# A change to a kernel

A Trainium2 kernel in raw Bass. Each change is traced through the code before it is run; then its result is given, and at the end why.

## The inputs

The reference program's inputs, by name, type and shape:

~~~text
x: float32 [2, 256, 512]
ctx_4096: float32 [2, 512, 512]
L0_attn_Wq: float32 [512, 512]
L0_attn_Wk: float32 [512, 128]
L0_attn_Wv: float32 [512, 128]
L0_attn_Wo: float32 [512, 512]
L0_xattn_Wq: float32 [512, 512]
L0_xattn_bq: float32 [512]
L0_xattn_Wk: float32 [512, 512]
L0_xattn_bk: float32 [512]
L0_ffn_w_gate: float32 [1376, 512]
L0_ffn_w_up: float32 [1376, 512]
L0_ffn_w_down: float32 [512, 1376]
~~~

## The kernel

This version passes the check below. Parts that the changes do not touch are left out, as marked.

~~~python
from contextlib import ExitStack
import numpy as np
import concourse.bass as bass
from concourse import mybir
F32 = mybir.dt.float32
F32R = mybir.dt.float32r
F16 = mybir.dt.float16
BF16 = mybir.dt.bfloat16
ALU = mybir.AluOpType
ACT = mybir.ActivationFunctionType
AX = mybir.AxisListType
P = 128
B, T, D = 2, 256, 512
TT = B * T // P
KD = D // P
HEADS, KV, DH = 32, 8, 16
GROUP = HEADS // KV
NG = B * KV
CTX = 512
PT = CTX // P
INNER = 1376
IT = 11
LAST = INNER - (IT - 1) * P
QK = (HEADS + KV) * DH
QKV = QK + KV * DH
WARM_UP = 3
MASKED = -1.0e30
EPS = 1e-5
ROUND = 1.5 * 2.0 ** 23
INTER_SCALE = 1.0 / 16
def inner_rows(it):
    return P if it < IT - 1 else LAST
def decoder_layer(nc, x_d, ctx_d, ctxT_d, wqkv_d, wo_d, xwq_d, xwk_d, bq_d, bk_d,
                  gate_d, up_d, down_d, ident_d, mask_d, rope_d, out_d):
    stack = ExitStack()
    with stack:
        def sb(name, shape, dt=F32, where=stack):
            return where.enter_context(nc.sbuf_tensor(name, shape, dt))
        def sb_twice(name, shape, where=stack):
            first = ExitStack()
            plain = sb(name, shape, F32, first)
            first.close()
            return plain, sb(name + "_r", shape, F32R, where)
        def sem(name):
            return stack.enter_context(nc.semaphore(name))
# ... lines 46 to 48 left out
        wqkv = sb("wqkv", [P, KD, QKV])
        wo, wo_r = sb_twice("wo", [P, KD, D])
        xwq, xwq_r = sb_twice("xwq", [P, KD, D])
        xwk, xwk_r = sb_twice("xwk", [P, KD, D])
        amat = sb("amat", [P, KD, D])
        gate_q = sb("gate_q", [P, KD, INNER], BF16)
        up_q = sb("up_q", [P, KD, INNER], BF16)
        ident = sb("ident", [P, P])
        identb = sb("identb", [P, P], BF16)
        maskb = sb("maskb", [P, P], BF16)
        maskf = sb("maskf", [P, P])
        rope = sb("rope", [P, 2, 2, DH])
        roped = sb("roped", [P, 2, QK])
        rope_tmp = sb("rope_tmp", [P, QK])
        ubc = sb("ubc", [P, D])
        bqk = sb("bqk", [P, 2, KD])
        bkbc = sb("bkbc", [P, KD, P])
        bqbc = sb("bqbc", [P, KD, P])
        dotp = sb("dotp", [P, 1])
        cvec = sb("cvec", [P, KD + 1])
        vaug = sb("vaug", [P, TT, KV, 2 * DH])
        stat = sb("stat", [P, 2, 6])
        mv = sb("mv", [P, 2, 2])
        veps = sb("veps", [P, 2])
        rstd = sb("rstd", [P, 2])
        neghalf = sb("neghalf", [P, 1])
        ones = sb("ones", [P, P])
        neground = sb("neground", [P, 1])
        mx = sb("mx", [P, 2, 2, GROUP])
        mT = sb("mT", [2 * GROUP, 2, P], F32R)
        oT = sb("oT", [P, 2, T])
        rden = sb("rden", [P, 2, 2, GROUP])
        part = sb("part", [P, 3, 5])
        tot = sb("tot", [P, 3])
        scl = sb("scl", [P, 3])
        inv = sb("inv", [P, 3])
        out_scale = sb("out_scale", [P, 2])
        xr = sb("xr", [P, TT])
        xmx = sb("xmx", [P, TT])
        xnb = sb("xnb", [P, TT])
        xsum = sb("xsum", [P, TT])
        xrs = sb("xrs", [P, TT])
        ctx_tok = [sb("ctx_tok0", [P, 2, D]), None]
        ctx_cols = roped[:, :, :].rearrange("p a b -> p (a b)")[:, 0:KD * T].rearrange("p (k q) -> p k q", k=KD)
        ctx_cols1 = [xwk_r[:, :, 0:T], xwk_r[:, :, T:2 * T]]
        down_q = wqkv[:, :, :].rearrange("p a b -> p (a b)").bitcast(BF16)[:, 0:IT * D]
# ... lines 95 to 132 left out
        ps = stack.enter_context(nc.psum_tensor("ps", [P, 8, D], F32))
        x_in = [sem(f"x_in{t}") for t in range(TT)]
        ident_in = sem("ident_in")
# ... lines 136 to 142 left out
        dot_ready, c_ready, neground_set = sem("dot_ready"), sem("c_ready"), sem("neground_set")
# ... lines 144 to 165 left out
        def bank(n, width=D):
            return ps[:, n, 0:width]
        TILE_BANK = (0, 5, 6, 7)
        def qkv_bank(t):
            return ps[:, (1, 3, 3)[t]:(3, 5, 5)[t], :].rearrange("p a b -> p (a b)")
        NST = 5
        def st_bank(s):
            return 5 + s % 3
        ACT_STACKS, DVE_STACKS = (0, 2, 4, 5, 6, 7, 8, 9), (1, 3)
        def st_evacuated(eng, s):
            if s >= 2 * NST:
                wait_side_read(eng, "st", s)
                return
            if s in ACT_STACKS:
                eng.wait_ge(stT_act, ACT_STACKS.index(s) + 1)
            else:
                eng.wait_ge(stT_dve, DVE_STACKS.index(s) + 1)
        def st_target(s):
            t, n = divmod(s, NST)
            if n < KV // 2:
                return qsT[t // 2][:, 4 * n:4 * n + 4, (t % 2) * P:(t % 2 + 1) * P]
            return ksT[:, 0:4, t * P:(t + 1) * P]
        def group(i):
            b, g = divmod(i, KV)
            return b, g, g // 2, 64 * (g % 2)
        def chunks(w):
            if w < 2:
                return [(P, k * INNER, INNER) for k in range(KD)]
            quarter = (IT - 1) * D // 4
            return [(P, k * quarter, quarter) for k in range(4)] + [(LAST, (IT - 1) * D, D)]
        def tern_target(w):
            return [gate_q[:, :, :].rearrange("p a b -> p (a b)"),
                    up_q[:, :, :].rearrange("p a b -> p (a b)"), down_q][w]
        CH = [0, 4, 8, 13]
        POOL_CHUNKS = [(0, 0), (0, 1), (1, 1)]
        DVE_CHUNKS = [(w, c) for w in range(3) for c in range(len(chunks(w))) if (w, c) not in POOL_CHUNKS]
        def wait_whole(eng, w, c):
            if (w, c) in POOL_CHUNKS:
                eng.wait_ge(pool_whole, POOL_CHUNKS.index((w, c)) + 1)
            else:
                eng.wait_ge(dve_whole, DVE_CHUNKS.index((w, c)) + 1)
        def norm_no(layer, t):
            return t if layer == 0 else TT + 4 * (t // 2) + 2 * (layer - 1) + t % 2
        BESIDE = [
            ([("abs", 0, 1)], [], [("pq", 3), ("abs", 0, 2)]),
            ([("rot", 3, 0)], [("st", 10), ("abs", 0, 3)], [("part", 0), ("pk", 3), ("hi", 3, 0)]),
            ([("rot", 3, 1)], [("st", 11), ("hi", 3, 1), ("lo", 3, 0)], [("a", 0, 0), ("whole", 0, 0)]),
            ([("lo", 3, 1), ("st", 12)], [("st", 13)],
             [("a", 0, 1), ("whole", 0, 1), ("tern", 0, 0), ("whole", 0, 2)]),
            ([("st", 14)], [("st", 15)], [("a", 1, 0), ("tern", 0, 1), ("whole", 0, 3)]),
            ([("st", 16)], [("st", 17), ("tern", 0, 2)], [("a", 1, 1), ("tern", 0, 3)]),
            ([("st", 18)], [("st", 19)], [("a", 2, 0)]),
            ([("abs", 1, 0)], [], [("a", 2, 1), ("abs", 1, 1)]),
            ([("abs", 1, 2)], [], [("a", 3, 0), ("abs", 1, 3)]),
            ([], [], [("part", 1), ("u", 0)]),
            ([], [], [("u", 1)]),
            ([("whole", 1, 0), ("whole", 1, 1), ("tern", 1, 0)], [("cc", 0)], [("c", 0), ("whole", 1, 2)]),
            ([("cc", 1), ("tern", 1, 1)], [], [("wo", 0), ("whole", 1, 3), ("tern", 1, 2)]),
            ([("wo", 1), ("tern", 1, 3)], [], [("n2", 0), ("a", 3, 1)]),
            ([("xT", 1, 0), ("n2", 1), ("high", "wo", 0)],
             [("xT", 1, 1)], [("c", 1), ("low", "wo", 0), ("high", "wo", 1), ("abs", 2, 0)]),
            ([("g", 0, 0), ("low", "wo", 1), ("high", "wo", 2), ("abs", 2, 1)], [],
             [("g", 0, 1), ("low", "wo", 2), ("high", "wo", 3), ("low", "wo", 3), ("abs", 2, 2), ("abs", 2, 3),
              ("abs", 2, 4)]),
            ([("xs", 0), ("part", 2)], [], [("xs", 1)]),
            ([("xpT", 0), ("whole", 2, 0)], [], [("xpT", 1), ("xo", 0), ("whole", 2, 1), ("tern", 2, 0)]),
            ([("n3", 0), ("xo", 1), ("tern", 2, 1)], [], [("xT", 2, 0)]),
            ([("n3", 1), ("hl", 0), ("cc", 2)], [],
             [("xT", 2, 1), ("hl", 1), ("whole", 2, 2), ("whole", 2, 3), ("whole", 2, 4), ("tern", 2, 2)]),
        ]
        AFTER = [("cc", 3), ("tern", 2, 3), ("wo", 2), ("tern", 2, 4), ("ffn", 0), ("n2", 2), ("wo", 3), ("ffn", 1),
                 ("xT", 1, 2), ("n2", 3), ("ffn", 2), ("high", "ctxT", 0), ("xT", 1, 3), ("high", "ctxT", 1),
                 ("low", "ctxT", 0), ("ffn", 3), ("low", "ctxT", 1), ("high", "ctxT", 2), ("high", "ctxT", 3),
                 ("g", 1, 0), ("low", "ctxT", 2), ("low", "ctxT", 3), ("high", "ctx", 0), ("high", "ctx", 1),
                 ("g", 1, 1), ("low", "ctx", 0), ("ffn", 4), ("high", "ctx", 2), ("high", "ctx", 3),
                 ("xs", 2), ("low", "ctx", 1), ("low", "ctx", 2), ("xs", 3), ("low", "ctx", 3), ("xpT", 2),
                 ("ffn", 5), ("xpT", 3), ("xo", 2), ("ffn", 6),
                 ("n3", 2), ("xo", 3), ("xT", 2, 2), ("hl", 2), ("ffn", 7), ("ffn", 8), ("n3", 3), ("ffn", 9),
                 ("xT", 2, 3), ("hl", 3)] + [("ffn", n) for n in range(10, 2 * IT + 2)]
        COLUMN_AT = {2: ("sum", 0), 10: ("sum", 1), 11: ("dot",), 17: ("sum", 2)}
        EARLY = 3
        ST_ON_ACT = (10, 11, 13, 15, 17, 19)
        UP_LOADS, CTX_LOAD, DOWN_LOADS = {4: (0, 1), 5: (2, 3)}, 8, {11: (0, 1), 12: (2, 3)}
        COLUMNS = sorted(COLUMN_AT)
        def column():
            return ps[:, 2, T:T + 1]
        def column_no(piece):
            return [COLUMN_AT[n] for n in COLUMNS].index(piece) + 1
        def beside(it, slot):
            return BESIDE[it][slot]
        in_bank = ("pq", "pk", "u", "st", "a", "c", "cc", "wo", "xT", "g", "xs", "xpT", "xo")
        SIDE_BANKS = (6, 7, 0, 1)
        side_at, used = {}, [0] * len(SIDE_BANKS)
        def take_banks(pieces, turns):
            for n, piece in enumerate([p for p in pieces if p[0] in in_bank]):
                s = turns[n % len(turns)]
                side_at[piece] = (s, used[s])
                used[s] += 1
# ... lines 264 to 267 left out
        proj_place = up_q[:, :, :].rearrange("p a b -> p (a b)").bitcast(F32)[:, 0:QK]
        def side_bank(*piece):
            return ps[:, SIDE_BANKS[side_at[piece][0]], :]
        def wait_side(eng, *piece):
            s, n = side_at[piece]
            eng.wait_ge(side_full[s], n + 1)
        def wait_side_read(eng, *piece):
            s, n = side_at[piece]
            eng.wait_ge(side_read[s], n + 1)
        split = {"wo": (wo, xwq_r, wo_r), "ctxT": (ctxT[1], ctxT1_hi, ctxT1_r), "ctx": (ctx_n[1], ctx1_hi, ctx_n1_r)}
        SPLITS = [p[1:] for p in [q for step in BESIDE for slot in step for q in slot] + AFTER if p[0] == "high"]
        EVACUATED = [p for p in [q for step in BESIDE for slot in step for q in slot] + AFTER
                     if p in (("cc", 2), ("cc", 3), ("g", 1, 0), ("g", 1, 1), ("xpT", 2), ("xpT", 3))]
        def wait_split(eng, name):
            eng.wait_ge(split_lo, 1 + max(n for n, s in enumerate(SPLITS) if s[0] == name))
        def low_part(name):
            return split[name][2]
        def side_done(*piece):
            return side_read[side_at[piece][0]]
        def whole(eng, unit, w, c):
            if ((w, c) in POOL_CHUNKS) != (unit is nc.gpsimd):
                return
            eng.wait_ge(inv_ready, w + 1)
            rows, at, n = chunks(w)[c]
            v = raw[0:rows, at:at + n]
            unit.tensor_scalar(v, v, inv[0:rows, w:w + 1], ROUND, ALU.mult, ALU.add
                               ).then_inc(pool_whole if unit is nc.gpsimd else dve_whole, 1)
        block = stack.enter_context(nc.Block())
        @block.sync
        def _(sp):
            def load_x(t):
                b, q = divmod(t, 2)
                sp.dma_start(x[:, t, :], x_d[b, q * P:(q + 1) * P, :]).then_inc(x_in[t], 16)
            load_x(0)
            sp.dma_start(ident[:, :], ident_d).then_inc(ident_in, 16)
            for k in range(KD):
                sp.dma_start(wqkv[:, k, :], wqkv_d[k * P:(k + 1) * P, :]).then_inc(wqkv_in[k], 16)
                if k < 2:
                    load_x(1 + k)
            load_x(3)
            sp.dma_start(xwq[:, :, :], xwq_d.rearrange("(k p) n -> p k n", p=P)).then_inc(xw_in, 16)
            sp.dma_start(xwk[:, :, :], xwk_d.rearrange("(k p) n -> p k n", p=P)).then_inc(xw_in, 16)
            raw_k = raw[:, 0:KD * INNER].rearrange("p (k n) -> p k n", k=KD)
            sp.dma_start(raw_k, gate_d.rearrange("(k p) n -> p k n", p=P)).then_inc(raw_in, 16)
            sp.dma_start(wo[:, :, :], wo_d.rearrange("(k p) n -> p k n", p=P)).then_inc(wo_in, 16)
            def load_context(b):
                sp.dma_start(ctxT[b][:, :, :], ctxT_d[b].rearrange("(k p) n -> p k n", p=P)
                             ).then_inc(ctxT_in[b], 16)
                sp.dma_start(ctx_n[b][:, :, :], ctx_d[b].rearrange("(k p) n -> p k n", p=P)
                             ).then_inc(ctx_in[b], 16)
            def place_maxima(i):
                b, g, gp, base = group(i)
                sp.wait_ge(m_sb, i + 1)
                sp.wait_ge(smax_ps, i + 1)
                for q in range(2):
                    sp.dma_start(qsT[b][base:base + 1, 4 * gp:4 * gp + 4, q * P:(q + 1) * P].bitcast(F32),
                                 mT[GROUP * q:GROUP * q + GROUP, i % 2, :].bitcast(F32)
                                 ).then_inc(m_placed[i % 2], 16)
            for i in range(NG):
                place_maxima(i)
                if i == CTX_LOAD:
                    for n in range(2 * NST, TT * NST):
                        wait_side(sp, "st", n)
                    load_context(0)
                if i in UP_LOADS:
# ... lines 333 to 354 left out
        def _(pool):
# ... lines 356 to 359 left out
            def root(n):
                pool.wait_ge(var_ready, n + 1)
                nc.gpsimd.tensor_tensor(rstd[:, n % 2:n % 2 + 1], veps[:, n % 2:n % 2 + 1],
                                        neghalf[:, :], ALU.pow).then_inc(rstd_ready, 1)
# ... lines 364 to 371 left out
            pool.wait_ge(const_in, 16 * 4)
            pool.wait_ge(ident_in, 16)
            nc.gpsimd.tensor_copy(identb[:, :], ident[:, :]).then_inc(bkbc_set, 1)
            nc.gpsimd.tensor_copy(maskb[:, :], maskf[:, :]).then_inc(bkbc_set, 1)
            nc.gpsimd.tensor_copy(bqbc[:, :, :], bqk[:, 0, :].unsqueeze(2).broadcast_to([P, KD, P])
# ... lines 377 to 379 left out
            def side(pieces):
                for piece in pieces:
                    if piece[0] == "whole":
                        whole(pool, nc.gpsimd, *piece[1:])
                    if piece[0] in ("wo", "xo"):
                        root(norm_no(1 if piece[0] == "wo" else 2, piece[1]))
# ... lines 386 to 399 left out
        def _(act):
# ... lines 401 to 404 left out
            def tile_T(t):
                act.wait_ge(xnT_ps, t + 1)
                nc.scalar.copy(xnT[:, :, t * P:(t + 1) * P],
                               bank(TILE_BANK[t]).rearrange("p (k q) -> p k q", k=KD)).then_inc(xnT_sb, 1)
# ... lines 409 to 424 left out
            def stacks(lo, hi):
                for s in range(lo, hi):
                    if s in ACT_STACKS:
                        act.wait_ge(stT_ps, s + 1)
                        nc.scalar.copy(st_target(s), bank(st_bank(s)).rearrange("p (a q) -> p a q", a=4)
                                       ).then_inc(stT_act, 1)
            def sum_abs(w, c):
                rows, at, n = chunks(w)[c]
                if c == 0:
                    act.wait_ge(raw_in, 16 * [1, 1 + KD, 2 + 2 * KD][w])
                    if w == 1:
                        act.wait_ge(rope_read, 2 * TT)
                nc.scalar.activation(tern_target(w)[0:rows, at:at + n], raw[0:rows, at:at + n], ACT.Abs,
                                     accum_out=part[0:rows, w, c:c + 1]).then_inc(abs_done, 1)
            def ternary(w, c):
                rows, at, n = chunks(w)[c]
                wait_whole(act, w, c)
                act.wait_ge(abs_done, CH[w + 1])
                act.wait_ge(neground_set, 1)
                nc.scalar.activation(tern_target(w)[0:rows, at:at + n], raw[0:rows, at:at + n], ACT.Sign,
                                     bias=neground[0:rows, :]).then_inc(tern_ready, 1)
            def xattn_prob(t):
                act.wait_ge(xnb_ready, t + 1)
                if t >= 2:
                    wait_side(act, "xpT", t - 2)
                nc.scalar.activation(xprob[:, t % 2, :], side_bank("xs", t), ACT.Exp, bias=xnb[:, t:t + 1],
                                     scale=D ** -0.5, accum_out=xsum[:, t:t + 1]).then_inc(side_done("xs", t), 1)
            def ffn_gate(n):
                it = n % IT
                r = inner_rows(it)
                act.wait_ge(gate_ps, n + 1)
                if n >= 2:
                    act.wait_ge(inter_ready, n - 1)
                nc.scalar.mul(gate_s[0:r, n % 2, :], ps[0:r, 0 + n % 2, 0:T], INTER_SCALE).then_inc(gate_sb, 1)
            def ffn_high(n):
                r = inner_rows(n % IT)
                act.wait_ge(inter_ready, n + 1)
                if n >= 3:
                    act.wait_ge(down_ps, 2 * (n - 2))
                nc.scalar.copy(in_hi[0:r, n % 3, :], inter[0:r, n % 2, :]).then_inc(in_hi_ready, 1)
            def side(pieces):
                for piece in pieces:
                    kind, arg = piece[0], piece[1:]
                    if kind == "high":
                        name, k = arg
                        if name == "wo":
                            wait_side(act, "wo", 1)
                            wait_side(act, "a", KD - 1, 1)
                            wait_side(act, "u", 1)
                        else:
                            act.wait_ge(ctxT_in[1] if name == "ctxT" else ctx_in[1], 16)
                        nc.scalar.copy(split[name][1][:, k, :], split[name][0][:, k, :]).then_inc(split_hi, 1)
                    if kind in ("a", "cc", "g", "xpT"):
                        wait_side(act, *piece)
                    if kind == "a":
                        m, half = arg
                        nc.scalar.copy(amat[:, m, half * T:(half + 1) * T], side_bank(*piece)[:, 0:T]
                                       ).then_inc(side_done(*piece), 1)
                    elif kind == "pq":
                        wait_side(act, *piece)
                        nc.scalar.copy(proj_place[:, 0:D], side_bank(*piece)).then_inc(side_done(*piece), 1)
                    elif kind == "pk":
                        wait_side(act, *piece)
                        nc.scalar.copy(vaug[:, arg[0], :, 0:DH], side_bank(*piece)[:, KV * DH:2 * KV * DH].rearrange(
                            "p (h d) -> p h d", h=KV)).then_inc(v_act, 1)
                        nc.scalar.copy(proj_place[:, D:QK], side_bank(*piece)[:, 0:KV * DH]
                                       ).then_inc(side_done(*piece), 1)
                    elif kind == "u":
                        wait_side(act, *piece)
                        cols = slice(arg[0] * T, (arg[0] + 1) * T)
                        nc.scalar.copy(ubc[:, cols], side_bank(*piece)[:, 0:T]).then_inc(side_done(*piece), 1)
                    elif kind == "hi":
                        heads_high(*arg)
                    elif kind == "st" and arg[0] in ST_ON_ACT:
                        wait_side(act, *piece)
                        nc.scalar.copy(st_target(arg[0]), side_bank(*piece).rearrange("p (a q) -> p a q", a=4)
                                       ).then_inc(side_done(*piece), 1)
                    elif kind == "abs":
                        sum_abs(*arg)
                    elif kind == "tern":
                        ternary(*arg)
                    elif piece in EVACUATED:
                        if kind == "cc":
                            if arg[0] == 2:
                                wait_side(act, "a", KD - 1, 1)
                                wait_side(act, "c", 1)
                            ins = nc.scalar.copy(ctx_cols1[0][:, :, arg[0] % 2 * P:(arg[0] % 2 + 1) * P],
                                                 side_bank(*piece).rearrange("p (k q) -> p k q", k=KD))
                        elif kind == "xpT":
                            ins = nc.scalar.copy(xprobT_hi[:, arg[0] % 2, :, :],
                                                 side_bank(*piece).rearrange("p (k q) -> p k q", k=PT))
                        else:
                            for j in range(2):
                                m = 2 * arg[1] + j
                                ins = nc.scalar.activation(gT1_hi[:, m, :], side_bank(*piece)[:, j * T:(j + 1) * T],
                                                           ACT.Identity, bias=cvec[:, m:m + 1])
                        ins.then_inc(evacuated_hi, 1)
                    elif kind == "cc":
                        nc.scalar.copy(ctx_cols[:, :, arg[0] % 2 * P:(arg[0] % 2 + 1) * P],
                                       side_bank(*piece).rearrange("p (k q) -> p k q", k=KD)
                                       ).then_inc(side_done(*piece), 1)
                    elif kind == "xT":
                        layer, t = arg
                        wait_side(act, *piece)
                        src = side_bank(*piece).rearrange("p (k q) -> p k q", k=KD)
                        if layer == 1:
                            nc.scalar.copy(xnT[:, :, t * P:(t + 1) * P], src).then_inc(side_done(*piece), 1)
                        else:
                            nc.scalar.copy(h_hi[:, :, t * P:(t + 1) * P], src).then_inc(hT_hi, 1)
                    elif kind == "g":
                        b, half = arg
                        for j in range(2):
                            m = 2 * half + j
                            ins = nc.scalar.activation(gT0[:, m, :],
                                                       side_bank(*piece)[:, j * T:(j + 1) * T],
                                                       ACT.Identity, bias=cvec[:, m:m + 1])
                        ins.then_inc(side_done(*piece), 1)
                    elif kind == "xs":
# ... lines 543 to 584 left out
        def _(dve):
            steps = [0]
            def link(ins):
                steps[0] += 1
                ins.then_inc(dve_step, 1)
                dve.wait_ge(dve_step, steps[0])
            def tile_of(n):
                return n if n < TT else 2 * ((n - TT) // 4) + n % 2
            def stats(n):
                s = n % 2
                link(nc.vector.bn_stats(stat[:, s, :], x[:, tile_of(n), :]))
                link(nc.vector.bn_aggr(mv[:, s, :], stat[:, s, :]))
                if n >= 2:
                    dve.wait_ge(rstd_ready, n - 1)
                nc.vector.tensor_scalar(veps[:, s:s + 1], mv[:, s, 1:2], EPS, None, ALU.add).then_inc(var_ready, 1)
            def normalise(n, transposed):
                s = n % 2
                dve.wait_ge(rstd_ready, n + 1)
                transposed()
                nc.vector.tensor_scalar(xn[:, s, :], x[:, tile_of(n), :], mv[:, s, 0:1], rstd[:, s:s + 1],
                                        ALU.subtract, ALU.mult).then_inc(xn_ready, 1)
            def rotate(t, e):
                lo, hi = (0, HEADS) if e == 0 else (HEADS, HEADS + KV)
                nh = hi - lo
                if t < EARLY:
                    dve.wait_ge(qkv_ps, 2 * t + e + 1)
                    src = qkv_bank(t)[:, lo * DH:]
                else:
                    name = ("pq" if e == 0 else "pk", t)
                    wait_side_read(dve, *name)
                    src = proj_place[:, lo * DH:hi * DH]
                if t >= 2:
                    dve.wait_ge(hi_ready, 2 * (t - 2) + e + 1)
                to = roped[:, t % 2, lo * DH:hi * DH]
                tmp = rope_tmp[:, lo * DH:hi * DH]
                halves = src[:, 0:nh * DH].rearrange("p (h e d) -> p h e d", e=2, d=DH // 2)
                cos = rope[:, t % 2, 0, :].unsqueeze(1).broadcast_to([P, nh, DH])
                nc.vector.tensor_tensor(to.rearrange("p (h d) -> p h d", d=DH),
                                        src[:, 0:nh * DH].rearrange("p (h d) -> p h d", d=DH), cos, ALU.mult)
                if e == 1 and t < EARLY:
                    nc.vector.tensor_copy(vaug[:, t, :, 0:DH], src[:, nh * DH:nh * DH + KV * DH].rearrange(
                        "p (h d) -> p h d", h=KV)).then_inc(v_sb, 1)
                for half in range(2):
                    sin = rope[:, t % 2, 1, half * 8:half * 8 + 8].unsqueeze(1).broadcast_to([P, nh, DH // 2])
                    ins = nc.vector.tensor_tensor(tmp.rearrange("p (h e d) -> p h e d", e=2, d=DH // 2)[:, :, half, :],
                                                  halves[:, :, 1 - half, :], sin, ALU.mult)
                ins.then_inc(rope_read, 1)
                dve.wait_ge(rope_read, 2 * t + e + 1)
                nc.vector.tensor_tensor(to, to, tmp, ALU.add).then_inc(roped_ready, 1)
            def heads_low(t, e):
                dve.wait_ge(hi_ready, 2 * t + e + 1)
                r = roped[:, t % 2, :].rearrange("p (h d) -> p h d", d=DH)
                s = stk[:, t % 2, :, :, :]
                w = s.bitcast(F32R)
                if e == 0:
                    nc.vector.tensor_tensor(w[:, 0:HEADS, 3, :], r[:, 0:HEADS, :], s[:, 0:HEADS, 1, :],
                                            ALU.subtract).then_inc(lo_ready, 1)
                else:
                    nc.vector.tensor_tensor(w[:, HEADS:, 2, :], r[:, HEADS:, :], s[:, HEADS:, 1, :],
                                            ALU.subtract).then_inc(lo_ready, 1)
            def stacks():
                for s in DVE_STACKS:
                    dve.wait_ge(stT_ps, s + 1)
                    nc.vector.tensor_copy(st_target(s), bank(st_bank(s)).rearrange("p (a q) -> p a q", a=4)
                                          ).then_inc(stT_dve, 1)
            link(nc.vector.memset(part[:, :, :], 0.0))
            for t in range(TT):
                dve.wait_ge(x_in[t], 16)
                stats(t)
                normalise(t, lambda: t >= 2 and dve.wait_ge(xnT_ps, t - 1))
            dve.wait_ge(const_in, 16 * 4)
            for t in range(2):
                rotate(t, 0)
                rotate(t, 1)
                if t == 1:
                    stacks()
                heads_low(t, 0)
                heads_low(t, 1)
            nc.vector.tensor_tensor_reduce(stat[:, 0, 0:KD], bqk[:, 0, :], bqk[:, 1, :], 1.0, 0.0,
                                           ALU.mult, ALU.add, dotp[:, :]).then_inc(dot_ready, 1)
            rotate(2, 0)
            rotate(2, 1)
            heads_low(2, 0)
            heads_low(2, 1)
            def scale_of(w):
                nc.vector.tensor_scalar(scl[:, w:w + 1], column(), 1.0 / (D * INNER), None,
                                        ALU.mult).then_inc(column_read, 1)
                dve.wait_ge(column_read, column_no(("sum", w)))
                link(nc.vector.tensor_scalar(tot[:, w:w + 1], scl[:, w:w + 1], EPS, None, ALU.add))
                nc.vector.reciprocal(inv[:, w:w + 1], tot[:, w:w + 1]).then_inc(inv_ready, 1)
            def sum_parts(w):
                dve.wait_ge(abs_done, CH[w + 1])
                nc.vector.tensor_reduce(tot[:, w:w + 1], part[:, w, :], AX.X, ALU.add).then_inc(tot_ready, 1)
            def add_self(t):
                wait_side(dve, "wo", t)
                nc.vector.tensor_tensor(x[:, t, :], x[:, t, :], side_bank("wo", t), ALU.add
                                        ).then_inc(side_done("wo", t), 1)
                wait_side_read(dve, "wo", t)
                stats(norm_no(1, t))
            def before(layer, t):
                n = norm_no(layer, t) - 2
                if n >= TT:
                    wait_side(dve, "xT", 1 + (n - TT) % 4 // 2, tile_of(n))
                else:
                    dve.wait_ge(xnT_ps, n + 1)
            def cross_input(t):
                normalise(norm_no(1, t), lambda: before(1, t))
                wait_side_read(dve, "u", 1)
                dve.wait_ge(column_read, column_no(("dot",)))
                dve.wait_ge(xn_ready, norm_no(1, t) + 1)
                link(nc.vector.tensor_tensor_reduce(rope_tmp[:, 0:D], xn[:, norm_no(1, t) % 2, :], ubc[:, :], 1.0,
                                                    0.0, ALU.mult, ALU.add, xr[:, t:t + 1]))
                link(nc.vector.tensor_tensor(xr[:, t:t + 1], xr[:, t:t + 1], cvec[:, KD:KD + 1], ALU.add))
            def x_bias(t):
                c = slice(t, t + 1)
                wait_side(dve, "xs", t)
                link(nc.vector.tensor_reduce(xmx[:, c], side_bank("xs", t), AX.X, ALU.max))
                link(nc.vector.tensor_tensor(xmx[:, c], xmx[:, c], xr[:, c], ALU.add))
                link(nc.vector.tensor_tensor(xnb[:, c], xr[:, c], xmx[:, c], ALU.subtract))
                nc.vector.tensor_scalar(xnb[:, c], xnb[:, c], D ** -0.5, None, ALU.mult).then_inc(xnb_ready, 1)
            def add_cross(t):
                wait_side_read(dve, "xs", t)
                link(nc.vector.reciprocal(xrs[:, t:t + 1], xsum[:, t:t + 1]))
                wait_side(dve, "xo", t)
                nc.vector.scalar_tensor_tensor(out=x[:, t, :], in0=side_bank("xo", t), scalar=xrs[:, t:t + 1],
                                               in1=x[:, t, :], op0=ALU.mult, op1=ALU.add
                                               ).then_inc(side_done("xo", t), 1)
                wait_side_read(dve, "xo", t)
                stats(norm_no(2, t))
            def h_low(t):
                dve.wait_ge(hT_hi, t + 1)
                nc.vector.tensor_tensor(h_lo[:, :, t * P:(t + 1) * P],
                                        side_bank("xT", 2, t).rearrange("p (k q) -> p k q", k=KD),
                                        h_hi[:, :, t * P:(t + 1) * P], ALU.subtract
                                        ).then_inc(side_done("xT", 2, t), 1)
            def ffn(n):
                if n < B * IT:
# ... lines 722 to 740 left out
            def low_parts(piece):
# ... lines 742 to 755 left out
                else:
                    ins = nc.vector.tensor_tensor(xprobT_lo[:, arg[0] % 2, :, :],
                                                  side_bank(*piece).rearrange("p (k q) -> p k q", k=PT),
                                                  xprobT_hi[:, arg[0] % 2, :, :].bitcast(F32), ALU.subtract)
                ins.then_inc(side_done(*piece), 1)
            def take_column(piece):
                dve.wait_ge(column_ps, column_no(piece))
                if piece[0] == "dot":
                    nc.vector.tensor_copy(cvec[:, KD:KD + 1], column()).then_inc(column_read, 1)
                    return
                scale_of(piece[1])
                if piece[1] == 2:
                    link(nc.vector.tensor_tensor(out_scale[:, 0:1], scl[:, 0:1], scl[:, 1:2], ALU.mult))
                    link(nc.vector.tensor_scalar(out_scale[:, 1:2], out_scale[:, 0:1], scl[:, 2:3],
                                                 1.0 / INTER_SCALE, ALU.mult, ALU.mult))
            def side(pieces):
                for piece in pieces:
                    kind, arg = piece[0], piece[1:]
                    if kind == "rot":
                        rotate(*arg)
                    elif kind == "low":
                        name, k = arg
                        dve.wait_ge(split_hi, SPLITS.index(arg) + 1)
                        whole_chunk = split[name][0][:, k, :]
                        nc.vector.tensor_tensor(low_part(name)[:, k, :], whole_chunk,
                                                split[name][1][:, k, :].bitcast(F32), ALU.subtract
                                                ).then_inc(split_lo, 1)
                    elif piece in EVACUATED:
                        low_parts(piece)
                    elif kind == "lo":
                        heads_low(*arg)
                    elif kind == "st" and arg[0] not in ST_ON_ACT:
                        wait_side(dve, *piece)
                        nc.vector.tensor_copy(st_target(arg[0]), side_bank(*piece).rearrange("p (a q) -> p a q", a=4)
                                              ).then_inc(side_done(*piece), 1)
                    elif kind == "c":
                        wait_side(dve, *piece)
                        row = rope_tmp[:, 0:T].rearrange("p (k q) -> p k q", q=P)
                        nc.vector.tensor_tensor(row, side_bank(*piece)[:, 0:T].rearrange("p (k q) -> p k q", q=P),
                                                ident[:, :].unsqueeze(1).broadcast_to([P, T // P, P]),
                                                ALU.mult).then_inc(side_done(*piece), 1)
                        wait_side_read(dve, *piece)
                        nc.vector.tensor_reduce(cvec[:, arg[0] * T // P:(arg[0] + 1) * T // P], row,
                                                AX.X, ALU.add).then_inc(c_ready, 1)
                    elif kind == "part":
                        sum_parts(*arg)
                    elif kind == "whole":
                        whole(dve, nc.vector, *arg)
                    elif kind == "wo":
                        add_self(*arg)
                    elif kind == "n2":
                        cross_input(*arg)
                    elif kind == "xs":
                        x_bias(*arg)
                    elif kind == "xo":
                        add_cross(*arg)
                    elif kind == "n3":
                        normalise(norm_no(2, arg[0]), lambda: before(2, arg[0]))
                    elif kind == "hl":
                        h_low(arg[0])
                    elif kind == "ffn":
                        ffn(*arg)
            dve.wait_ge(consts_set, 3)
            for it in range(NG + 4):
# ... lines 820 to 826 left out
                if 0 <= i < NG:
                    b, g, gp, base = group(i)
                    dve.wait_ge(oT_ps, i + 1)
                    o = ps[:, 7, T:2 * T].rearrange("p (q h e) -> p q h e", q=2, h=GROUP)
                    link(nc.vector.reciprocal(rden[:, i % 2, :, :], o[:, :, :, DH]))
                    for q in range(2):
                        nc.vector.tensor_tensor(
# ... lines 834 to 841 left out
                if i < NG:
# ... lines 843 to 845 left out
                    nc.vector.tensor_reduce(mx[:, i % 2, 0, :], bank(0).rearrange("p (h k) -> p h k", h=GROUP),
                                            AX.X, ALU.max).then_inc(max_done, 1)
                    nc.vector.tensor_reduce(mx[:, i % 2, 1, :],
                                            ps[:, 1:3, :].rearrange("p a (h k) -> p (a h) k", h=2),
                                            AX.X, ALU.max).then_inc(max_done, 1)
                side(beside(it, 1) + beside(it, 2))
            side(AFTER)
        @block.tensor
        def _(pe):
            def transpose_tile(to, src):
                for k in range(KD):
                    mm = nc.tensor.transpose(to[:, k * P:(k + 1) * P], src[:, k * P:(k + 1) * P], ident[:, :])
                return mm
            def tile_T(t):
                pe.wait_ge(xn_ready, t + 1)
                transpose_tile(bank(TILE_BANK[t]), xn[:, t % 2, :]).then_inc(xnT_ps, 1)
            def project(out, t, e):
                lo, hi = ((0, D), (D, QKV))[e]
                for k in range(KD):
                    if t == 0:
                        pe.wait_ge(wqkv_in[k], 16)
                    mm = nc.tensor.matmul(out, xnT[:, k, t * P:(t + 1) * P], wqkv[:, k, lo:hi],
                                          start=(k == 0), stop=(k == KD - 1))
                return mm
            def stack_T(to, s):
                t = s // NST
                for a in range(4):
                    h = 8 * (s - NST * t) + 2 * a
                    mm = nc.tensor.transpose(to[:, a * P:(a + 1) * P],
                                             stk[:, t % 2, h:h + 2, :, :].rearrange("p h c d -> p (h c d)"),
                                             ident[:, :])
                return mm
            def stacks(t):
                for s in range(NST * t, NST * t + NST):
                    if s < 3:
                        pe.wait_ge(xnT_sb, TILE_BANK.index(st_bank(s)) + 1)
                    pe.wait_ge(lo_ready, 2 * t + 1 + (s % NST) // (NST - 1))
                    if s >= 3:
                        st_evacuated(pe, s - 3)
                    stack_T(bank(st_bank(s)), s).then_inc(stT_ps, 1)
            def three_passes(to, left, left_lo, right, right_lo):
                for k in range(KD):
                    for n, (lhs, rhs) in enumerate(((left, right), (left, right_lo), (left_lo, right))):
                        mm = nc.tensor.matmul(to, lhs(k), rhs(k), start=(k == 0 and n == 0),
                                              stop=(k == KD - 1 and n == 2))
                return mm
            def side_products(pieces):
                for piece in pieces:
                    kind, arg = piece[0], piece[1:]
                    if piece in side_at:
                        s, n = side_at[piece]
                        to = side_bank(*piece)
                        if n >= 1:
                            pe.wait_ge(side_read[s], n)
                    if kind in ("u", "a", "c"):
                        pe.wait_ge(xw_in, 32)
                    if kind == "pq":
                        pe.wait_ge(xnT_sb, arg[0] + 1)
                        mm = project(to, arg[0], 0)
                    elif kind == "pk":
                        mm = project(to[:, 0:QKV - D], arg[0], 1)
                    elif kind == "st":
                        n = arg[0]
                        pe.wait_ge(lo_ready, 2 * (n // NST) + 1 + (n % NST) // (NST - 1))
                        mm = stack_T(to, n)
                    elif kind == "a":
                        m, half = arg
                        for k in range(KD):
                            mm = nc.tensor.matmul(to[:, 0:T], xwq[:, k, m * P:(m + 1) * P],
                                                  xwk[:, k, half * T:(half + 1) * T],
                                                  start=(k == 0), stop=(k == KD - 1))
                    elif kind in ("u", "c"):
                        bias, w = (bkbc, xwq) if kind == "u" else (bqbc, xwk)
                        for k in range(KD):
                            mm = nc.tensor.matmul(to[:, 0:T], bias[:, k, :], w[:, k, arg[0] * T:(arg[0] + 1) * T],
                                                  start=(k == 0), stop=(k == KD - 1))
                    elif kind == "cc":
                        t = arg[0]
                        pe.wait_ge(norm_done, 2 * KV * (t // 2 + 1))
                        mm = transpose_tile(to, ctx_tok[t // 2][:, t % 2, :])
                    elif kind == "wo":
                        t = arg[0]
                        wait_side_read(pe, "cc", t)
                        pe.wait_ge(wo_in, 16)
                        cols = slice(t % 2 * P, (t % 2 + 1) * P)
                        if t >= 2:
                            wait_split(pe, "wo")
                            mm = three_passes(to, lambda k: ctx_cols1[0][:, k, cols],
                                              lambda k: ctx_cols1[1][:, k, cols],
                                              lambda k: split["wo"][1][:, k, :], lambda k: low_part("wo")[:, k, :])
                        for k in range(KD if t < 2 else 0):
                            mm = nc.tensor.matmul(to, ctx_cols[:, k, cols], wo[:, k, :],
                                                  start=(k == 0), stop=(k == KD - 1))
                    elif kind == "xT":
                        n = norm_no(*arg)
                        pe.wait_ge(xn_ready, n + 1)
                        mm = transpose_tile(to, xn[:, n % 2, :])
                    elif kind == "g":
                        b, half = arg
                        wait_side_read(pe, "xT", 1, 2 * b)
                        wait_side_read(pe, "xT", 1, 2 * b + 1)
                        wait_side_read(pe, "a", KD - 1, 1)
                        pe.wait_ge(c_ready, 2)
                        pe.wait_ge(column_read, column_no(("dot",)))
                        for j in range(2):
                            m = 2 * half + j
                            for k in range(KD):
                                mm = nc.tensor.matmul(to[:, j * T:(j + 1) * T], amat[:, k, m * P:(m + 1) * P],
                                                      xnT[:, k, b * T:(b + 1) * T],
                                                      start=(k == 0), stop=(k == KD - 1))
                    elif kind == "xs":
                        t = arg[0]
                        b = t // 2
                        wait_side_read(pe, "g", b, 0)
                        wait_side_read(pe, "g", b, 1)
                        pe.wait_ge(ctxT_in[b], 16)
                        cols = slice(t % 2 * P, (t % 2 + 1) * P)
                        if b == 1:
                            wait_split(pe, "ctxT")
                            mm = three_passes(to, lambda k: gT1_hi[:, k, cols], lambda k: gT1_lo[:, k, cols],
                                              lambda k: ctxT1_hi[:, k, :], lambda k: low_part("ctxT")[:, k, :])
                        for m in range(KD if b == 0 else 0):
                            mm = nc.tensor.matmul(to, gT0[:, m, cols], ctxT[b][:, m, :],
                                                  start=(m == 0), stop=(m == KD - 1))
                    elif kind == "xpT":
                        t = arg[0]
                        wait_side_read(pe, "xs", t)
                        mm = transpose_tile(to, xprob[:, t % 2, :])
                    elif kind == "xo":
                        t = arg[0]
                        wait_side_read(pe, "xpT", t)
                        pe.wait_ge(ctx_in[t // 2], 16)
                        if t >= 2:
                            wait_split(pe, "ctx")
                            mm = three_passes(to, lambda k: xprobT_hi[:, t % 2, k, :],
                                              lambda k: xprobT_lo[:, t % 2, k, :],
                                              lambda k: ctx1_hi[:, k, :], lambda k: low_part("ctx")[:, k, :])
                        for k in range(PT if t < 2 else 0):
                            mm = nc.tensor.matmul(to, xprobT[:, t % 2, k, :], ctx_n[t // 2][:, k, :],
                                                  start=(k == 0), stop=(k == PT - 1))
# ... lines 986 to 993 left out
            def ffn_up(n):
# ... lines 995 to 997 left out
                if it == 0:
                    for t in (2 * b, 2 * b + 1):
                        wait_side_read(pe, "xT", 2, t)
                if n == 0:
                    for s in (2, 3):
# ... lines 1003 to 1033 left out
            for _ in range(WARM_UP):
                nc.tensor.matmul(bank(7), ones[:, :], ones[:, :].unsqueeze(1).broadcast_to([P, 4, P]),
                                 start=True, stop=True)
            pe.wait_ge(ident_in, 16)
            tile_T(0)
            for t in range(2):
# ... lines 1040 to 1085 left out
            def maxima_T(i):
                pe.wait_ge(max_done, 2 * (i + 1))
                nc.tensor.transpose(ps[0:2 * GROUP, 2, 0:P], mx[:, i % 2, :, :].rearrange("p q h -> p (q h)"),
                                    ident[:, :]).then_inc(mT_ps, 1)
            def column_sum(piece):
                if piece[0] == "dot":
                    pe.wait_ge(dot_ready, 1)
                    terms = dotp[:, :]
                else:
                    pe.wait_ge(tot_ready, piece[1] + 1)
                    terms = tot[:, piece[1]:piece[1] + 1]
                nc.tensor.matmul(column(), ones[:, :], terms, start=True, stop=True).then_inc(column_ps, 1)
            def scores_by_key(i):
                b, g, gp, base = group(i)
# ... lines 1100 to 1128 left out
            def output_T(i):
                pe.wait_ge(pv_sb, i + 1)
                for q in range(2):
                    mm = nc.tensor.transpose(ps[:, 7, T + q * P:T + (q + 1) * P], oT[:, i % 2, q * P:(q + 1) * P],
                                             ident[:, :])
                mm.then_inc(oT_ps, 1)
# ... lines 1135 to 1157 left out
def kernel(**inputs):
# ... lines 1159 to 1180 left out
    args = [nc.dram_tensor(k, v.shape, F32, kind="ExternalInput").ap() for k, v in arrays.items()]
    out = nc.dram_tensor("out_dram", (B, T, D), F32, kind="ExternalOutput").ap()
# ... lines 1183 to 1186 left out
~~~

## The check

Each version is built for the chip and then run in the instruction-level simulator with its race detector on. The run must end, and the outputs must be finite and agree with the reference within bounds. A version can fail by a data race, a semaphore race, a deadlock, NaN or inf, wrong values, a read of memory that it has not written, or a refusal by the build. The simulator fills memory that was never written with NaN and refuses most reads of bytes that still belong to an earlier tile.

## Change 1, to the kernel above

~~~diff
--- before.py
+++ after.py
@@ -73,6 +73,7 @@
         rstd = sb("rstd", [P, 2])
         neghalf = sb("neghalf", [P, 1])
         ones = sb("ones", [P, P])
+        fold = sb("fold", [P, 32])
         neground = sb("neground", [P, 1])
         mx = sb("mx", [P, 2, 2, GROUP])
         mT = sb("mT", [2 * GROUP, 2, P], F32R)
@@ -214,16 +215,16 @@
              [("a", 0, 1), ("whole", 0, 1), ("tern", 0, 0), ("whole", 0, 2)]),
             ([("st", 14)], [("st", 15)], [("a", 1, 0), ("tern", 0, 1), ("whole", 0, 3)]),
             ([("st", 16)], [("st", 17), ("tern", 0, 2)], [("a", 1, 1), ("tern", 0, 3)]),
-            ([("st", 18)], [("st", 19)], [("a", 2, 0)]),
-            ([("abs", 1, 0)], [], [("a", 2, 1), ("abs", 1, 1)]),
-            ([("abs", 1, 2)], [], [("a", 3, 0), ("abs", 1, 3)]),
-            ([], [], [("part", 1), ("u", 0)]),
-            ([], [], [("u", 1)]),
-            ([("whole", 1, 0), ("whole", 1, 1), ("tern", 1, 0)], [("cc", 0)], [("c", 0), ("whole", 1, 2)]),
+            ([("st", 18)], [], [("st", 19)]),
+            ([("abs", 1, 0)], [], [("a", 2, 0), ("abs", 1, 1)]),
+            ([("abs", 1, 2)], [], [("u", 0), ("abs", 1, 3)]),
+            ([], [], [("part", 1), ("u", 1)]),
+            ([], [], [("c",)]),
+            ([("whole", 1, 0), ("whole", 1, 1), ("tern", 1, 0)], [("cc", 0)], [("a", 2, 1), ("whole", 1, 2)]),
             ([("cc", 1), ("tern", 1, 1)], [], [("wo", 0), ("whole", 1, 3), ("tern", 1, 2)]),
-            ([("wo", 1), ("tern", 1, 3)], [], [("n2", 0), ("a", 3, 1)]),
+            ([("wo", 1), ("tern", 1, 3)], [], [("n2", 0), ("a", 3, 0)]),
             ([("xT", 1, 0), ("n2", 1), ("high", "wo", 0)],
-             [("xT", 1, 1)], [("c", 1), ("low", "wo", 0), ("high", "wo", 1), ("abs", 2, 0)]),
+             [("xT", 1, 1)], [("a", 3, 1), ("low", "wo", 0), ("high", "wo", 1), ("abs", 2, 0)]),
             ([("g", 0, 0), ("low", "wo", 1), ("high", "wo", 2), ("abs", 2, 1)], [],
              [("g", 0, 1), ("low", "wo", 2), ("high", "wo", 3), ("low", "wo", 3), ("abs", 2, 2), ("abs", 2, 3),
               ("abs", 2, 4)]),
@@ -507,7 +508,7 @@
                         if kind == "cc":
                             if arg[0] == 2:
                                 wait_side(act, "a", KD - 1, 1)
-                                wait_side(act, "c", 1)
+                                wait_side(act, "c")
                             ins = nc.scalar.copy(ctx_cols1[0][:, :, arg[0] % 2 * P:(arg[0] % 2 + 1) * P],
                                                  side_bank(*piece).rearrange("p (k q) -> p k q", k=KD))
                         elif kind == "xpT":
@@ -653,6 +654,7 @@
                 stats(t)
                 normalise(t, lambda: t >= 2 and dve.wait_ge(xnT_ps, t - 1))
             dve.wait_ge(const_in, 16 * 4)
+            dve.wait_ge(ident_in, 16)
             for t in range(2):
                 rotate(t, 0)
                 rotate(t, 1)
@@ -666,6 +668,7 @@
             rotate(2, 1)
             heads_low(2, 0)
             heads_low(2, 1)
+            link(nc.vector.tensor_reduce(fold[:, :], ident[:, :].rearrange("p (j r) -> p r j", r=32), AX.X, ALU.add))
             def scale_of(w):
                 nc.vector.tensor_scalar(scl[:, w:w + 1], column(), 1.0 / (D * INNER), None,
                                         ALU.mult).then_inc(column_read, 1)
@@ -790,13 +793,12 @@
                                               ).then_inc(side_done(*piece), 1)
                     elif kind == "c":
                         wait_side(dve, *piece)
-                        row = rope_tmp[:, 0:T].rearrange("p (k q) -> p k q", q=P)
-                        nc.vector.tensor_tensor(row, side_bank(*piece)[:, 0:T].rearrange("p (k q) -> p k q", q=P),
-                                                ident[:, :].unsqueeze(1).broadcast_to([P, T // P, P]),
+                        row = rope_tmp[:, 0:KD * 32].rearrange("p (k r) -> p k r", k=KD)
+                        nc.vector.tensor_tensor(row, side_bank(*piece)[:, 0:KD * 32].rearrange("p (k r) -> p k r", k=KD),
+                                                fold[:, :].unsqueeze(1).broadcast_to([P, KD, 32]),
                                                 ALU.mult).then_inc(side_done(*piece), 1)
                         wait_side_read(dve, *piece)
-                        nc.vector.tensor_reduce(cvec[:, arg[0] * T // P:(arg[0] + 1) * T // P], row,
-                                                AX.X, ALU.add).then_inc(c_ready, 1)
+                        nc.vector.tensor_reduce(cvec[:, 0:KD], row, AX.X, ALU.add).then_inc(c_ready, 1)
                     elif kind == "part":
                         sum_parts(*arg)
                     elif kind == "whole":
@@ -914,11 +916,18 @@
                             mm = nc.tensor.matmul(to[:, 0:T], xwq[:, k, m * P:(m + 1) * P],
                                                   xwk[:, k, half * T:(half + 1) * T],
                                                   start=(k == 0), stop=(k == KD - 1))
-                    elif kind in ("u", "c"):
-                        bias, w = (bkbc, xwq) if kind == "u" else (bqbc, xwk)
+                    elif kind == "u":
                         for k in range(KD):
-                            mm = nc.tensor.matmul(to[:, 0:T], bias[:, k, :], w[:, k, arg[0] * T:(arg[0] + 1) * T],
+                            mm = nc.tensor.matmul(to[:, 0:T], bkbc[:, k, :], xwq[:, k, arg[0] * T:(arg[0] + 1) * T],
                                                   start=(k == 0), stop=(k == KD - 1))
+                    elif kind == "c":
+                        for k in range(KD):
+                            for j in range(P // 32):
+                                mm = nc.tensor.matmul(
+                                    to[32 * j:32 * j + 32, 0:KD * 32].rearrange("p (m r) -> p m r", m=KD),
+                                    bqbc[:, k, 0:32],
+                                    xwk[:, k, :].rearrange("p (m j r) -> p j m r", m=KD, r=32)[:, j],
+                                    start=(k == 0), stop=(k == KD - 1), tile_position=(0, 32 * j))
                     elif kind == "cc":
                         t = arg[0]
                         pe.wait_ge(norm_done, 2 * KV * (t // 2 + 1))
@@ -945,7 +954,7 @@
                         wait_side_read(pe, "xT", 1, 2 * b)
                         wait_side_read(pe, "xT", 1, 2 * b + 1)
                         wait_side_read(pe, "a", KD - 1, 1)
-                        pe.wait_ge(c_ready, 2)
+                        pe.wait_ge(c_ready, 1)
                         pe.wait_ge(column_read, column_no(("dot",)))
                         for j in range(2):
                             m = 2 * half + j
~~~

### Trace

1. Diff in order.
   - New SBUF tensor `fold` [P, 32] F32, 128 bytes per partition.
   - `BESIDE` steps 6 to 14 reshuffled: `st 19` goes to slot 2, `u` goes to 8 and 9, one `("c",)` sits at 10, `a 2 1` at 11, `a 3 0` at 13, `a 3 1` at 14 slot 2.
   - ACT `cc 2` waits on `"c"` instead of `"c", 1`.
   - DVE waits `ident_in` 16, then builds `fold` from `ident` after `heads_low(2, 1)`.
   - DVE `c`: one product of [P, 4, 32] into `rope_tmp`, one reduce into `cvec[:, 0:4]`.
   - PE: `u` keeps its form; `c` becomes 16 matmuls in four column tiles.
   - PE `g` waits `c_ready` 1 instead of 2.

2. Space. `fold` adds 128 bytes. Some allocations are left out, so the total cannot be formed, and the growth is small.

3. Is the new `c` arithmetic right?
   - For tile j the moving view is `xwk[:, k, :]` as "p (m j r) -> p j m r" at j, giving columns 128m + 32j + r. For j=0, m=3, r=31 that is 415; for j=3, m=3, r=31 it is 511.
   - Output partition 32j+i, column 32m+r, holds c[128m+32j+r] for every i.
   - `fold[p, r]` sums ident[p, 32j'+r] over j', which is 1 exactly when p%32 == r.
   - The product followed by the sum over r yields c[128m+32j+i] = c[128m+p]. This is the layout that `cvec[:, m]` needs.

4. Are the groups open together in one bank safe? For k=0 each of the four j matmuls has start true, and they write partitions 0-31, 32-63, 64-95 and 96-127. The Trainium skill's PSUM page makes the clear per bank and quadrant, and says groups in different quadrants are independent. Stops at k=3 close all four. The tile position (0, 32j) agrees with contraction from partition 0 and output at 32j. Different column tiles may share a bank. Output is 128 fp32 columns and the stationary operand is [128, 32]. Nothing fails here.

5. Is `fold` written before it is read? DVE waits for `ident_in`, reduces under `link`, and reads `fold` only in the loop on the same engine. Closed. The `rope_tmp` row of `c` at step 10 comes after the last rotate (step 3) and before `n2 0` (step 13). The product's `side_read` increment is awaited before the reduce. Closed.

6. Do the tuples resolve? `("c",)` has kind `c` and empty arg. `side_bank("c")`, `wait_side(dve, "c")` and `side_done("c")` all look up `("c",)`. DVE no longer indexes `arg[0]`. `c_ready` gets one increment, and `g` asks for 1. Closed.

7. Moved pieces against buffer reuse. `u 1` at step 9 precedes `n2 0` at 13, which waits for its read. `amat` readers wait for `a 3 1`. `xwq` is overwritten through `xwq_r` by ACT's `("high", "wo", k)`, which is guarded by:
   `wait_side(act, "wo", 1)`, `wait_side(act, "a", KD - 1, 1)`, `wait_side(act, "u", 1)`.
   With KD = 4 the middle one is `a 3 1`. Data order is therefore preserved. The question becomes whether that wait can be met.

8. Where is `a 3 1` relative to the first high copy? In the passing code it was at step 13 slot 2, and `high wo 0` was at step 14 slot 0, so PE had issued it one step earlier. After the change, step 14 reads:
   - slot 0: `xT 1 0`, `n2 1`, `high wo 0`
   - slot 1: `xT 1 1`
   - slot 2: `a 3 1`, `low wo 0`, `high wo 1`, `abs 2 0`.
   ACT at slot 0 evacuates `xT 1 0`, then blocks at `high wo 0` until PE completes `a 3 1` of slot 2.

9. Can PE reach `a 3 1` while ACT stands there? PE in `side_products` does, for a piece with n >= 1: `pe.wait_ge(side_read[s], n)`. The turns passed to `take_banks` are left out, but the printed users limit them. During step 14 a group i is still active (NG = 16). Banks 0, 1 and 2 are read each step by the DVE maxima (`bank(0)`, `ps[:, 1:3, :]`), and bank 7 columns 256 to 511 carry `o`. `SIDE_BANKS` is (6, 7, 0, 1), and `xT` needs all 512 columns. Only bank 6, side index 0, is compatible with those uses while the groups run.

10. Counting on index 0: let `xT 1 0` have number q. Then `xT 1 1` has q+1 and `a 3 1` has q+2.
    - PE `a 3 1` waits for `side_read[0]` >= q+2, so the read of `xT 1 1` must have finished.
    - The `xT 1 1` read is `nc.scalar.copy(xnT..., src).then_inc(side_done(*piece), 1)` on ACT, in slot 1.
    - ACT's slot 1 stands behind slot 0, where `high wo 0` waits for `side_full[0]` >= q+3.
    - `side_full[0]` reaches q+3 only when `a 3 1` completes on PE.
    ACT waits for PE and PE waits for ACT: a cycle. ACT instruction waits are served in its stream order, so the later copy cannot pass the blocked one.

11. Could the hidden ACT loop body avoid it? Running slots 0, 1 and 2 back to back still puts `high wo 0` before the copy of `xT 1 1`; only handling slot 1 before slot 0 would help, and that would contradict PE's bank numbering, since the `xT 1 0` read must come before PE produces `xT 1 1`. Both `xT` evacuations belong to ACT, with `high wo 0` directly following the first. DVE offers no escape: neither `n2 1` nor any DVE piece increments for `xT 1 1`.

12. Could some other increment satisfy `side_read[0]`? The step 14 pieces in a bank are only `xT 1 0`, `xT 1 1` and `a 3 1`. `high` and `low` pieces increment `split_hi` and `split_lo`. `side_full` cannot be met early either. The cycle stays.

13. Remaining moves, briefly. `a 3 0` at step 13 and `a 2 1` at step 11 have no such early waiter. `cc 2` waiting on `c` and `a 3 1` is in AFTER. `st 19` on ACT moves from slot 1 to slot 2; its target precedes any use by the last groups only through left-out lines, so no claim is made. The hidden turns are an assumption behind step 10.

14. Weighing. The column-tiled `c` is sound. The step 14 order makes ACT's `high wo 0` wait for a product that PE can issue only after ACT's next evacuation. This holds on every schedule and comes before any output, so the forecast is a hang.

Verdict before the run: it deadlocks (chance of passing: 5 in 100).

### Result

The version deadlocked.

~~~text
DeadlockException: Deadlock detected!
simulate(): machine quiescent with 18 timeline(s) still parked — deadlock:
  core 0 I-1087: parked on SemWait { wait: SyncWait { sync_type: semaphore, id: 151, ant_name: Some("split_hi"), wait_mode: sem_ge_imm, wait_value: Some(1), wait_reg: None }, receive_overhead_ns: 7 }
  core 0 I-151: parked on SemWait { wait: SyncWait { sync_type: semaphore, id: 157, ant_name: Some("m_sb"), wait_mode: sem_ge_imm, wait_value: Some(15), wait_reg: None }, receive_overhead_ns: 0 }
  core 0 I-2263: parked on SemWait { wait: SyncWait { sync_type: semaphore, id: 144, ant_name: Some("side_read0"), wait_mode: sem_ge_imm, wait_value: Some(28), wait_reg: None }, receive_overhead_ns: 12 }
  core 0 I-245: parked on SemWait { wait: SyncWait { sync_type: semaphore, id: 159, ant_name: Some("exp_done"), wait_mode: sem_ge_imm, wait_value: Some(14), wait_reg: None }, receive_overhead_ns: 35 }
[cut]
~~~

## Trying a fix

Steps 8 to 10 found it. Recounting side index 0 gives `("a", 3, 1)` number 28, so `side_read0` at 28 is its wait; `split_hi` at 1 is the DVE's for `("high", "wo", 0)`. The message is cut. The copy must follow `("a", 3, 1)`; moving it keeps the product's new step.

~~~diff
--- before.py
+++ after.py
@@ -224,6 +224,7 @@
             ([("cc", 1), ("tern", 1, 1)], [], [("wo", 0), ("whole", 1, 3), ("tern", 1, 2)]),
             ([("wo", 1), ("tern", 1, 3)], [], [("n2", 0), ("a", 3, 0)]),
-            ([("xT", 1, 0), ("n2", 1), ("high", "wo", 0)],
-             [("xT", 1, 1)], [("a", 3, 1), ("low", "wo", 0), ("high", "wo", 1), ("abs", 2, 0)]),
+            ([("xT", 1, 0), ("n2", 1)],
+             [("xT", 1, 1)],
+             [("a", 3, 1), ("high", "wo", 0), ("low", "wo", 0), ("high", "wo", 1), ("abs", 2, 0)]),
             ([("g", 0, 0), ("low", "wo", 1), ("high", "wo", 2), ("abs", 2, 1)], [],
              [("g", 0, 1), ("low", "wo", 2), ("high", "wo", 3), ("low", "wo", 3), ("abs", 2, 2), ("abs", 2, 3),
~~~

ACT now evacuates both `xT` pieces and `("a", 3, 1)` before the first high copy, so every wait of that copy can be met. The order of `SPLITS` and all bank numbers stay, and the DVE's low piece still follows its high piece. No space is added. The remaining risk is a second fault after step 14, or in the column-tiled `c`, that the hang hid; the traced data order makes a pass likely. Chance of passing: 86 in 100.

The patched version passed the check.

The run confirms that the cycle is gone and that no fault hidden behind it fails the check; the patched version was not run on a chip. The patch cures the fault. It gives up only ACT's chance to make the first high copy in slot 0. Placing `("a", 3, 1)` in slot 2 of step 13 could be another place to mend; it was not run. The try's number 28 assumes side index 0 throughout, a guess at the left-out `take_banks` calls.

## Why change 1 failed

The rule comes from the code: an engine serves its own waits in order, and a wait needs an increment that can still come. Before the change, ACT met the wait for `a 3 1` in a later step than the product's, and the product needed no evacuation that stood behind that wait in ACT's order. The Trainium skill lists unsatisfiable semaphore waits as a cause of kernel hangs, so a chip would hang too; no chip run is shown.

The trace in hindsight. The forecast was right. Step 10 decided it, with steps 8 and 9 before it. Step 5 is false in "the last rotate (step 3)": `("rot", 3, 1)` stands in step 2. Step 13 is false in "is in AFTER": `("cc", 2)` stands in the last `BESIDE` entry, step 19. Neither touches the cycle. Step 9 inferred the side bank because the `take_banks` calls are left out; the parked wait agrees with that inference. Steps 3 and 4 on the tiled `c` are supported by the patched version, which keeps that code and passed in the simulator.

To carry over. When a product is moved later in a shared schedule, find every wait on it that another engine meets earlier in its own order, and check that everything the product itself waits for, its bank's release included, can come without passing that wait.
